# A change to a kernel

A Trainium2 kernel in raw Bass. Each change is traced through the code before it is run; then its result is given, and at the end why.

## The inputs

From the reference program:

~~~python
kernel_name = 'mk_decoder_postln_d1_seqx_r8_1fe567'
~~~

The reference program's inputs, by name, type and shape:

~~~text
x: float32 [32, 128, 128]
ctx_1024: float32 [32, 128, 128]
fside_BxS2_0: float32 [32, 128]
L0_attn_ln0_w: float32 [128]
L0_attn_ln0_b: float32 [128]
L0_attn_ln1_w: float32 [4, 128]
L0_attn_ln1_b: float32 [4, 128]
L0_attn_ln2_w: float32 [4, 128]
L0_attn_ln2_b: float32 [4, 128]
L0_attn_time_decay: float32 [4, 128]
L0_attn_time_first: float32 [4, 128]
L0_attn_tmk: float32 [4, 128]
L0_attn_tmv: float32 [4, 128]
L0_attn_tmr: float32 [4, 128]
L0_attn_Wk: float32 [4, 128, 128]
L0_attn_Wv: float32 [4, 128, 128]
L0_attn_Wr: float32 [4, 128, 128]
L0_attn_Wo: float32 [4, 128, 128]
L0_attn_cmk: float32 [4, 128]
L0_attn_cmr: float32 [4, 128]
L0_attn_Wck: float32 [4, 512, 128]
L0_attn_Wcv: float32 [4, 128, 512]
L0_attn_Wcr: float32 [4, 128, 128]
L0_xattn_Wq: float32 [128, 128]
L0_xattn_Wk: float32 [128, 128]
L0_xattn_Wv: float32 [128, 128]
L0_xattn_Wo: float32 [128, 128]
L0_ffn_router_W: float32 [2, 128, 6]
L0_ffn_router_b: float32 [2, 6]
L0_ffn_gate_bias: float32 [2, 6]
L0_ffn_exp_Wup: float32 [6, 128, 128]
L0_ffn_exp_bup: float32 [6, 128]
L0_ffn_exp_Wg: float32 [6, 128, 128]
L0_ffn_exp_bg: float32 [6, 128]
L0_ffn_exp_Wdown: float32 [6, 128, 128]
L0_ffn_exp_bdown: float32 [6, 128]
L0_ffn_share_Wup: float32 [128, 256]
L0_ffn_share_bup: float32 [256]
L0_ffn_share_Wg: float32 [128, 128]
L0_ffn_share_bg: float32 [128]
L0_ffn_share_Wdown: float32 [128, 128]
L0_ffn_share_bdown: float32 [128]
L0_ffn_norm_w: float32 [2, 128]
~~~

## The kernel

This version passes the check below. Parts that the changes do not touch are left out, as marked.

~~~python
from contextlib import ExitStack
import concourse.bass as bass
from concourse import mybir
P = 128
LAYERS = 4
ROWS = 4
N = ROWS * P
PAD = P + 1
STREAMS = 2
HEADS = 16
HEAD = P // HEADS
GROUPS = HEADS // 4
SPAN = P // 4
WINDOWS = 4 * (SPAN + HEAD)
EXPERTS = 6
SHARED = 2
ROUNDS = 2
FF = 4
EPS = 1e-5
# ... lines 20 to 32 left out
TURNS = ROUNDS * STREAMS * UNITS
ROW_LN0W, ROW_LN0B, ROW_NORM, ROW_RB, ROW_GB = 0, P, 2 * P, 4 * P, 4 * P + ROUNDS * EXPERTS
ROW_N = ROW_GB + ROUNDS * EXPERTS
WROWS = 2 * EXPERTS + SHARED
SIGNALS = [
    "x_loaded", "ctx_loaded", "bias_loaded", "stored",
    "var", "rstd", "xn", "xT", "h", "r_ready", "k_ready", "v_ready", "sr", "kp", "args",
    "decays", "den", "inv", "act_own", "rwkv", "wo", "mixed2", "kf", "relu", "squared", "cr", "sig", "cv", "x_new",
# ... lines 41 to 46 left out
ADDED = dict(
    {name: 16 for name in ("x_loaded", "ctx_loaded", "stored")}, bias_loaded=32,
    **{name: 2 * LAYERS + 2 + ROUNDS for name in ("var", "rstd")}, xn=2 * LAYERS + 2,
    **{name: 2 * LAYERS + 1 + ROUNDS for name in ("xT", "h")},
    **{name: LAYERS for name in ("r_ready", "k_ready", "v_ready", "sr", "kp", "den", "inv", "act_own", "rwkv", "wo",
                                 "mixed2", "cr", "sig", "cv")},
    **{name: 3 * LAYERS for name in ("args", "decays")},
# ... lines 54 to 57 left out
    **{name: ROUNDS for name in ("x_new", "gate", "gate_max", "gate_exp", "w_split", "wT", "wT_out", "z_done")},
    **{name: ROUNDS * UNITS for name in ("up", "h_out", "g_ready", "silu", "t_out", "z_part")},
    wb=ROUNDS * EXPERTS, next_var=2, next_rstd=2)
def past(name, p):
    return ADDED[name] * p
def turn(q):
    return q // (STREAMS * UNITS), q // UNITS % STREAMS, q % UNITS
def network(nc, xs, ctxT, biasT, bias_rows, wl, wx, we, wrout, vec, rows, bdown, const, dup, out):
    PAIRS = out.shape[0] // (ROWS * STREAMS)
    with ExitStack() as ctx:
# ... lines 68 to 75 left out
        WROUT = sb("WROUT", [P, ROUNDS * EXPERTS])
# ... lines 77 to 80 left out
        IDENT = CONST[:, 0:P]
# ... lines 82 to 99 left out
        xn = per_stream("xn", [P, ROWS, P])
# ... lines 101 to 117 left out
        mvar = per_stream("mvar", [P, ROWS, 2])
        veps = per_stream("veps", [P, ROWS])
        rstd = per_stream("rstd", [P, ROWS])
# ... lines 121 to 139 left out
        ps = [ctx.enter_context(nc.psum_tensor(f"ps{s}", [P, 4, N], F32)) for s in range(STREAMS)]
# ... lines 141 to 150 left out
        xa = xn
# ... lines 152 to 165 left out
        sig = {n: [ctx.enter_context(nc.semaphore(f"{n}{s}")) for s in range(STREAMS)] for n in SIGNALS}
        dve_own = [ctx.enter_context(nc.semaphore(f"dve_own{s}")) for s in range(STREAMS)]
        used = [q for pair in sig.values() for q in pair] + dve_own
        def slots(p):
            for k in range(1 if p else 0, 2 * LAYERS + 1):
                time_mix = (k % 2, k // 2) if k < 2 * LAYERS else None
                channel_mix = ((k - 1) % 2, (k - 1) // 2) if k else None
                yield time_mix, channel_mix
# ... lines 174 to 177 left out
        def done(s, ins):
            ins.then_inc(dve_own[s], 1)
            steps[s] += 1
            return steps[s]
        def ahead_stats(dve, s, src):
# ... lines 183 to 188 left out
            nc.vector.tensor_scalar(next_veps[s][:, :], next_mvar[s][:, :, 1], EPS, None, ALU.add).then_inc(
                sig["next_var"][s], 1)
        def ahead_norm(dve, s, nth=1):
            dve.wait_ge(sig["next_rstd"][s], nth)
            for b in range(ROWS):
                n = done(s, nc.vector.tensor_scalar(x1[s][:, b, :], x0[s][:, b, :], next_mvar[s][:, b, 0:1],
                                                    next_rstd[s][:, b:b + 1], ALU.subtract, ALU.mult))
            dve.wait_ge(dve_own[s], n)
            row = ROWB[:, ROW_LN0W:ROW_LN0W + P].unsqueeze(1).broadcast_to([P, ROWS, P])
            n = done(s, nc.vector.tensor_tensor(x1[s], x1[s], row, ALU.mult))
            dve.wait_ge(dve_own[s], n)
            row = ROWB[:, ROW_LN0B:ROW_LN0B + P].unsqueeze(1).broadcast_to([P, ROWS, P])
            n = done(s, nc.vector.tensor_tensor(x1[s], x1[s], row, ALU.add))
# ... lines 202 to 206 left out
        with nc.Block() as block:
# ... lines 208 to 240 left out
            def _(dve):
# ... lines 242 to 246 left out
                nc.vector.tensor_scalar(REST[:, :], VECS[:, VEC["tmk"]:VEC["tmk"] + 5 * LAYERS], -1.0, 1.0, ALU.mult,
                                        ALU.add).then_inc(setup["rest"], 1)
# ... lines 249 to 251 left out
                nc.vector.tensor_reduce(PLACE[:, :], IDENT.rearrange("p (a t d) -> p t a d", t=4, d=HEAD), AX.XY,
                                        ALU.add)
                nc.vector.tensor_copy(ONES2[:, :], CONST[:, P + 38:P + 39].broadcast_to([P, P]))
                nc.vector.tensor_copy(WSEL[:, :], CONST[0:WROWS, P + 40:P + 40 + EXPERTS])
                nc.vector.tensor_scalar(ZTOP[:, :], VECS[:, VEC["first"]:VEC["first"] + LAYERS], -1.0, TOP,
                                        ALU.mult, ALU.add)
# ... lines 258 to 261 left out
                for l in range(LAYERS):
                    nc.vector.tensor_scalar(WPAD[:, l, :], WPAD[:, l, :], NEGW[:, l:l + 1], None,
                                            ALU.subtract).then_inc(setup["consts"], 1)
# ... lines 265 to 290 left out
        with nc.Block() as block:
            both = range(STREAMS)
            @block.sync
            def _(sp):
                for p in range(PAIRS):
# ... lines 296 to 306 left out
                        sp.wait_ge(sig["cv"][s], past("cv", p + 1))
                        sp.dma_start(brow[s][:, :], bias_rows[:, first * P:first * P + N]).then_inc(
                            sig["bias_loaded"][s], 16)
                    if p < PAIRS - 1:
                        for s in both:
                            sp.wait_ge(sig["var"][s], past("var", p) + 2 * LAYERS)
                            load_x(sp, s, ROWS * (STREAMS * (p + 1) + s))
                    for s in both:
                        first = ROWS * (STREAMS * p + s)
                        sp.wait_ge(sig["xn"][s], past("xn", p + 1))
                        sp.dma_start(out[first:first + ROWS, :, :].rearrange("b t c -> t b c"), xn[s][:, :, :]
                                     ).then_inc(sig["stored"][s], 16)
                for s in both:
                    sp.wait_ge(sig["stored"][s], past("stored", PAIRS))
            @block.gpsimd
            def _(pool):
                for p in range(PAIRS):
                    order = []
                    for time_mix, channel_mix in slots(0):
                        order += [part[0] for part in (time_mix, channel_mix) if part]
                    seen = [0, 0]
                    def root(s):
                        seen[s] += 1
# ... lines 330 to 336 stand in the diff
                    if p < PAIRS - 1:
                        for s in both:
                            ahead_root(pool, s, past("next_var", p) + 1)
                    root(0)
                    if p < PAIRS - 1:
                        for s in both:
                            ahead_root(pool, s, past("next_var", p) + 2)
                    root(1)
# ... lines 345 to 350 stand in the diff
                for p in range(PAIRS):
                    def transposes(s, src, bank):
                        for b in range(ROWS):
                            last = nc.tensor.transpose(ps[s][:, bank, b * P:(b + 1) * P], src[s][:, b, :], IDENT)
                        return last
                    def token_major(s, src, w, bank, first=True, stop=True):
                        for b in range(ROWS):
                            last = nc.tensor.matmul(ps[s][:, bank, b * P:(b + 1) * P], src[:, b * P:(b + 1) * P], w,
                                                    start=first and b == 0, stop=stop, skip_group_check=True)
                        return last
                    def product(s, w, src, bank, start=True, stop=True):
                        return nc.tensor.matmul(ps[s][:, bank, :], w, src, start=start, stop=stop)
                    def shifted_product(s, l, i, which, bank):
                        into = ps[s][:, bank, :].rearrange("p (b t) -> p b t", t=P)
                        nc.tensor.matmul(into, W[:, LAYER_W * l + which, :], inner(hp[s]), start=True, stop=False)
                        return nc.tensor.matmul(into, WREST[:, l, i, :], before(hp[s]), start=False, stop=True)
                    def keep_turning(s, bank, count):
                        for _ in range(count):
                            nc.tensor.matmul(ps[s][:, bank, 0:P], IDENT, IDENT, start=True, stop=True)
                    def turned_rows(p, s, l):
                        if l:
                            pe.wait_ge(sig["xn"][s], past("xn", p) + 2 * l)
                        else:
# ... lines 374 to 376 left out
                        transposes(s, xn if l else first_xn, 0).then_inc(sig["xT"][s], 1)
# ... lines 378 to 404 left out
                    def turned(s):
                        pe.wait_ge(sig["xn"][s], past("xn", p) + 2 * LAYERS)
                        transposes(s, xn, 0).then_inc(sig["xT"][s], 1)
# ... lines 408 to 410 left out
                    def scores_by_query(s, b):
# ... lines 412 to 424 left out
                        for g in range(4):
                            part = slice(32 * g, 32 * g + 32)
                            last = nc.tensor.matmul(ps[s][:, g, :].rearrange("p (t k) -> p t k", t=4),
                                                    qn[s][part, toks], km[s][part, :, toks], start=False, stop=True,
                                                    skip_group_check=True)
                        last.then_inc(sig["s_ready"][s], 1)
                    def turn_maxima(s, b):
# ... lines 432 to 434 left out
                        keep_turning(s, 3, 3)
                    def scores_by_key(s, b):
# ... lines 437 to 439 left out
                            nc.tensor.matmul(ps[s][:, g, :], ONES2[parts, :],
                                             mT[s][parts, :, :].rearrange("p t q -> p (t q)"),
                                             start=True, stop=False, skip_group_check=True)
                        toks = slice(b * P, (b + 1) * P)
                        for t in range(4):
                            for g in range(4):
                                part = slice(32 * g, 32 * g + 32)
                                last = nc.tensor.matmul(ps[s][:, g, t * P:(t + 1) * P], km[s][part, t, toks],
                                                        qn[s][part, toks], start=False, stop=t == 3,
                                                        skip_group_check=True)
                        last.then_inc(sig["st_ready"][s], 1)
                    def weighted(s, b):
                        pe.wait_ge(sig["probs"][s], past("probs", p) + b + 1)
                        for t in range(4):
                            at = slice(SPAN * t, SPAN * (t + 1))
                            for g in range(4):
                                nc.tensor.matmul(ps[s][SPAN * g:SPAN * (g + 1), 0, 0:P], vz[s][:, 4 * b + g, at],
                                                 probs[s][:, g, t * P:(t + 1) * P], start=t == 0, stop=t == 3,
                                                 skip_group_check=True)
                            for g in range(4):
                                last = nc.tensor.matmul(ps[s][SPAN * g:SPAN * (g + 1), 0, P:2 * P], ow[:, at],
                                                        probs[s][:, g, t * P:(t + 1) * P], start=False, stop=t == 3,
                                                        skip_group_check=True)
                        last.then_inc(sig["pv"][s], 1)
                    for time_mix, channel_mix in slots(p):
                        if channel_mix and time_mix:
                            keep_turning(time_mix[0], 3, 22)
                        elif channel_mix:
                            keys_and_values(0)
                            keep_turning(1, 3, 12)
                        if time_mix:
                            s, l = time_mix
                            turned_rows(p, s, l)
                        if channel_mix:
                            c, m = channel_mix
                            v = LAYER_W * m
                            pe.wait_ge(sig["xn"][c], past("xn", p) + 2 * m + 1)
                            transposes(c, xn, 0).then_inc(sig["xT"][c], 1)
                            if not time_mix:
                                turned(0)
                        if time_mix:
                            key(p, s, l)
                            receptance(p, s, l)
                            value(p, s, l)
                        if not channel_mix:
                            keep_turning(s, 0, 32)
                        if channel_mix:
                            pe.wait_ge(sig["mixed2"][c], past("mixed2", p) + m + 1)
                            features(c, m, 0)
                        if channel_mix:
                            features(c, m, 1)
                        if channel_mix:
                            features(c, m, 2)
                            features(c, m, 3)
                            if not time_mix:
                                queries(0)
                            pe.wait_ge(sig["relu"][c], past("relu", p) + FF * m + 1)
                            for part, (rows, w_part) in enumerate(((inner(hp[c]), W[:, v + WCR, :]),
                                                                   (before(hp[c]), WREST[:, m, 3, :]))):
                                for b in range(ROWS):
                                    last = nc.tensor.matmul(ps[c][:, 0, b * P:(b + 1) * P], rows[:, b, :], w_part,
                                                            start=part == 0 and b == 0, stop=part == 1,
                                                            skip_group_check=True)
                            last.then_inc(sig["cr"][c], 1)
                            features_out(c, m, 0)
                            features_out(c, m, 1)
                            if not time_mix:
                                scores_by_query(0, 0)
                        if time_mix:
# ... lines 509 to 533 left out
                    keep_turning(0, 3, 8)
# ... lines 535 to 537 left out
                    def turned_tokens(s, j):
                        if j == 0:
                            pe.wait_ge(sig["xn"][s], past("xn", p) + 2 * LAYERS + 1)
                        else:
                            pe.wait_ge(sig["x_new"][s], past("x_new", p) + j)
                        transposes(s, x if j else xn, 0).then_inc(sig["xT"][s], 1)
# ... lines 544 to 557 left out
                    def router(s, j):
                        pe.wait_ge(sig["h"][s], past("h", p) + 2 * LAYERS + 2 + j)
                        for b in range(ROWS):
                            last = nc.tensor.matmul(ps[s][:, 2, b * EXPERTS:(b + 1) * EXPERTS],
# ... lines 562 to 564 left out
                        last.then_inc(sig["gate"][s], 1)
                    def turned_weights(s, j):
                        pe.wait_ge(sig["w_split"][s], past("w_split", p) + j + 1)
                        for b in range(ROWS):
                            last = nc.tensor.transpose(ps[s][0:WROWS, 2, b * P:(b + 1) * P], wts[s][:, b, :], IDENT)
                        last.then_inc(sig["wT"][s], 1)
# ... lines 571 to 578 left out
                    def down(q):
# ... lines 580 to 585 left out
                        for b in range(ROWS):
                            last = nc.tensor.matmul(ps[s][:, 3, b * P:(b + 1) * P],
                                                    wT[s][:, b * P:(b + 1) * P].bitcast(F32), BDOWN[:, :],
                                                    start=False, stop=True, skip_group_check=True)
                        last.then_inc(sig["z_done"][s], 1)
# ... lines 591 to 594 left out
                    for q in range(TURNS):
# ... lines 596 to 611 left out
                        elif p < PAIRS - 1:
# ... lines 613 to 619 left out
                    if p < PAIRS - 1:
                        keep_turning(0, 0, 8)
                        time_mixed(p + 1, 0, 0)
            @block.scalar
            def _(act):
                for p in range(PAIRS):
# ... lines 626 to 632 left out
                    def keys_kept(s):
                        act.wait_ge(sig["kT"][s], past("kT", p) + 1)
                        for t in range(4):
                            last = nc.scalar.activation(km[s][:, t, :], ps[s][:, 2, :], ACT.Identity,
                                                        scale=PLACE[:, t:t + 1])
                        last.then_inc(sig["k_kept"][s], 1)
# ... lines 639 to 659 left out
                    def decays(p, s, l):
                        nc.scalar.preload_act_table_set("natural_log_exp_and_others")
                        act.wait_ge(sig["args"][s], past("args", p) + 3 * l + 1)
                        nc.scalar.activation(inner(cc[s]), inner(cc[s]), ACT.Exp).then_inc(sig["decays"][s], 1)
                        act.wait_ge(sig["args"][s], past("args", p) + 3 * l + 2)
                        nc.scalar.activation(inner(aa[s]), inner(aa[s]), ACT.Exp, scale=-1.0).then_inc(
                            sig["decays"][s], 1)
                        act.wait_ge(sig["args"][s], past("args", p) + 3 * l + 3)
                        nc.scalar.activation(zz[s], zz[s], ACT.Exp, bias=vecs("first", l)).then_inc(
                            sig["decays"][s], 1)
# ... lines 670 to 683 left out
                    for time_mix, channel_mix in slots(p):
                        if time_mix:
                            s, l = time_mix
                            normed_h(p, s, l, 1)
                        if channel_mix:
                            c, m = channel_mix
                            normed_h(p, c, m, 2)
                            if not time_mix:
                                keys_kept(0)
                                tokens_kept(0)
                        if time_mix:
# ... lines 695 to 698 left out
                        if time_mix:
                            decays(p, s, l)
# ... lines 701 to 703 left out
                        if channel_mix:
                            relu(c, m, 2)
                            relu(c, m, 3)
                            if not time_mix:
# ... lines 708 to 710 left out
                            if not time_mix:
                                values_kept(0)
                        if time_mix:
# ... lines 714 to 767 left out
                        nc.scalar.activation(gt[s][:, :, :], gt[s][:, :, :], ACT.Exp).then_inc(sig["gate_exp"][s], 1)
                    def weights_out(s, j):
                        act.wait_ge(sig["wT"][s], past("wT", p) + j + 1)
                        nc.scalar.activation(wT[s], ps[s][0:WROWS, 2, :], ACT.Identity).then_inc(sig["wT_out"][s], 1)
                    turned_out(0, 0)
                    up_out(0)
                    for q in range(TURNS):
                        j, s, u = turn(q)
                        silu(q)
                        if q < TURNS - 1:
                            up_out(q + 1)
                        if q == 0:
                            weights_raised(0, 0)
                        if u == SHARED - 1:
                            weights_out(s, j)
                        if q < TURNS - UNITS:
                            later, other = j + s, 1 - s
                            if u == 4:
                                turned_out(other, later)
                            if u == 7:
                                weights_raised(other, later)
                        elif p < PAIRS - 1:
                            if u == 1:
                                normed_h(p + 1, 0, 0, 1)
                            if u == 3:
                                key_and_receptance(p + 1, 0, 0)
                    if p < PAIRS - 1:
                        decays(p + 1, 0, 0)
                        inverse_of(p + 1, 0, 0)
            @block.vector
            def _(dve):
                steps[:] = [0, 0]
                for p in range(PAIRS):
                    norms = [0, 0]
                    halves = [0, 0]
                    def need(s, n):
                        dve.wait_ge(dve_own[s], n)
                    def variances(s, src, eps, rms=False):
                        for b in range(ROWS):
                            n = done(s, nc.vector.bn_stats(stats[s][:, b, :], src[s][:, b, :]))
                        need(s, n)
                        for b in range(ROWS):
                            n = done(s, nc.vector.bn_aggr(mvar[s][:, b, :], stats[s][:, b, :]))
                        need(s, n)
                        if rms:
                            n = done(s, nc.vector.tensor_tensor(msq[s][:, :], mvar[s][:, :, 0], mvar[s][:, :, 0],
                                                                ALU.mult))
                            need(s, n)
                            nc.vector.scalar_tensor_tensor(veps[s][:, :], msq[s][:, :], eps, mvar[s][:, :, 1],
                                                           ALU.add, ALU.add).then_inc(sig["var"][s], 1)
                        else:
                            nc.vector.tensor_scalar(veps[s][:, :], mvar[s][:, :, 1], eps, None, ALU.add).then_inc(
                                sig["var"][s], 1)
                    def normed(s, dst, src):
                        norms[s] += 1
                        dve.wait_ge(sig["rstd"][s], past("rstd", p) + norms[s])
                        for b in range(ROWS):
                            last = nc.vector.tensor_scalar(dst[s][:, b, :], src[s][:, b, :], mvar[s][:, b, 0:1],
                                                           rstd[s][:, b:b + 1], ALU.subtract, ALU.mult)
                        return last
                    def vecs(name, l):
                        return VECS[:, VEC[name] + l:VEC[name] + l + 1]
                    def back(s, l, n):
                        dve.wait_ge(sig["h"][s], past("h", p) + 2 * l + n)
                        need(s, done(s, nc.vector.tensor_tensor(dh[s][:, :, :], inner(hp[s]), before(hp[s]),
                                                                ALU.subtract)))
                    def mix(s, l, dst, name):
                        return nc.vector.scalar_tensor_tensor(
                            dst[s][:, :].rearrange("p (b t) -> p b t", t=P), dh[s][:, :, :], vecs(name, l),
                            before(hp[s]), ALU.mult, ALU.add)
                    def bias_parts(s):
                        dve.wait_ge(sig["bias_loaded"][s], past("bias_loaded", p) + 32)
                        need(s, done(s, nc.vector.tensor_scalar(brow[s][:, :], brow[s][:, :], HEAD ** 0.5, None,
                                                                ALU.mult)))
                        need(s, done(s, nc.vector.tensor_copy(bhi[s][:, :], brow[s][:, :])))
                        need(s, done(s, nc.vector.tensor_scalar(bhi[s][:, :], bhi[s][:, :].bitcast(F32), PART, None,
                                                                ALU.mult)))
                        nc.vector.tensor_tensor(bsp[s][:, :], brow[s][:, :], bhi[s][:, :].bitcast(F32),
                                                ALU.subtract).then_inc(sig["bias_split"][s], 1)
# ... lines 847 to 851 left out
                    def maxima_to_blocks(s, b):
                        dve.wait_ge(sig["mT"][s], past("mT", p) + b + 1)
                        nc.vector.tensor_tensor(mT[s][:, :, :],
                                                ps[s][:, 0, 0:P].unsqueeze(1).broadcast_to([P, GROUPS, P]),
                                                NEGEYE.unsqueeze(2).broadcast_to([P, GROUPS, P]),
                                                ALU.mult).then_inc(sig["mT_out"][s], 1)
                    def first_normed(s):
                        for b in range(ROWS):
                            last = nc.vector.tensor_scalar(
                                first_xn[s][:, b, :], x1[s][:, b, :], next_mvar[s][:, b, 0:1],
                                next_rstd[s][:, b:b + 1], ALU.subtract, ALU.mult)
                        last.then_inc(sig["first_xn"][s], 1)
                    def arguments(p, s, l):
                        dve.wait_ge(sig["kp"][s], past("kp", p) + l + 1)
                        need(s, done(s, nc.vector.tensor_tensor_scan(flat(pp[s]), WPAD[:, l, :], flat(kp[s]), FAR,
                                                                     ALU.add, ALU.max)))
                        need(s, done(s, nc.vector.tensor_tensor(ee[s][:, :, :], inner(kp[s]), before(pp[s]),
                                                                ALU.subtract)))
                        nc.vector.tensor_scalar(inner(cc[s]), ee[s][:, :, :], NEGW[:, l:l + 1], 0.0, ALU.add,
                                                ALU.min).then_inc(sig["args"][s], 1)
                        nc.vector.tensor_scalar(inner(aa[s]), ee[s][:, :, :], NEGW[:, l:l + 1], 0.0, ALU.add,
# ... lines 873 to 875 left out
                    def numerators(p, s, l):
                        v = ps[s][:, 2, :].rearrange("p (b t) -> p b t", t=P)
                        dve.wait_ge(sig["v_ready"][s], past("v_ready", p) + l + 1)
                        dve.wait_ge(sig["decays"][s], past("decays", p) + 3 * l + 1)
                        n_cv = done(s, nc.vector.tensor_tensor(inner(cv[s]), inner(cc[s]), v, ALU.mult))
                        dve.wait_ge(sig["decays"][s], past("decays", p) + 3 * l + 2)
                        n_b = done(s, nc.vector.tensor_tensor_scan(flat(sbb[s]), flat(aa[s]), flat(cc[s]), 0.0,
                                                                   ALU.mult, ALU.add))
                        dve.wait_ge(sig["decays"][s], past("decays", p) + 3 * l + 3)
                        done(s, nc.vector.tensor_tensor(num[s][:, :, :], zz[s], v, ALU.mult))
                        need(s, n_b)
                        nc.vector.tensor_tensor(den[s][:, :, :], zz[s], before(sbb[s]), ALU.add).then_inc(
                            sig["den"][s], 1)
                        return n_cv
                    def gated(p, s, l, n_cv):
                        need(s, n_cv)
                        n_a = done(s, nc.vector.tensor_tensor_scan(flat(sa[s]), flat(aa[s]), flat(cv[s]), 0.0,
                                                                   ALU.mult, ALU.add))
                        need(s, n_a)
                        need(s, done(s, nc.vector.tensor_tensor(num[s][:, :, :], num[s][:, :, :], before(sa[s]),
                                                                ALU.add)))
                        dve.wait_ge(sig["sr"][s], past("sr", p) + l + 1)
                        rows = sr[s][:, :].rearrange("p (b t) -> p b t", t=P)
                        if p and (s, l) == (0, 0):
                            n_sr = done(s, nc.vector.scalar_tensor_tensor(
                                num[s][:, :, :], rows, 1.0, num[s][:, :, :], ALU.add, ALU.mult))
                        else:
                            n_sr = done(s, nc.vector.tensor_tensor(num[s][:, :, :], num[s][:, :, :], rows, ALU.mult))
                        dve.wait_ge(sig["inv"][s], past("inv", p) + l + 1)
                        need(s, n_sr)
                        nc.vector.tensor_tensor(num[s][:, :, :], num[s][:, :, :], den[s][:, :, :],
                                                ALU.mult).then_inc(sig["rwkv"][s], 1)
                    def rows_added(p, s, l):
                        dve.wait_ge(sig["wo"][s], past("wo", p) + l + 1)
                        rows = ps[s][:, 0, :].rearrange("p (b t) -> p b t", t=P)
                        if p and (s, l) == (0, 0):
                            need(s, done(s, nc.vector.scalar_tensor_tensor(x[s][:, :, :], rows, 0.5, x1[s], ALU.mult,
                                                                           ALU.add)))
                        else:
# ... lines 915 to 920 stand in the diff
                            if l:
                                normed(s, xn, x).then_inc(sig["xn"][s], 1)
                            elif p == 0:
                                first_normed(s)
                        if channel_mix:
                            c, m = channel_mix
# ... lines 927 to 932 stand in the diff
                            back(c, m, 2)
                            mix(c, m, mk, "cmk").then_inc(sig["mixed2"][c], 1)
                            if not time_mix:
# ... lines 936 to 941 stand in the diff
                        if channel_mix:
                            dve.wait_ge(sig["sig"][c], past("sig", p) + m + 1)
                            dve.wait_ge(sig["cv"][c], past("cv", p) + m + 1)
                            need(c, done(c, nc.vector.tensor_tensor(sr[c][:, :], sr[c][:, :], ps[c][:, 1, :],
                                                                    ALU.mult)))
                            need(c, done(c, nc.vector.tensor_tensor(
                                x[c][:, :, :], x[c][:, :, :], sr[c][:, :].rearrange("p (b t) -> p b t", t=P), ALU.add)))
                            if m == LAYERS - 1:
                                need(c, done(c, nc.vector.tensor_tensor(x[c][:, :, :], x[c][:, :, :], x0[c][:, :, :],
                                                                        ALU.add)))
                            variances(c, x, EPS)
                    maxima(0, 0)
                    normed(1, xa, x).then_inc(sig["xn"][1], 1)
                    maxima_to_blocks(0, 0)
                    bias_parts(1)
                    for b in range(ROWS):
                        if b:
                            maxima(0, b)
                            maxima_to_blocks(0, b)
                        maxima(1, b)
                        maxima_to_blocks(1, b)
                    def heads_divided(s):
                        dve.wait_ge(sig["inverse"][s], past("inverse", p) + 1)
                        nc.vector.tensor_tensor(hT[s], hT[s], inv[s], ALU.mult).then_inc(sig["divided"][s], 1)
                    def heads_added(s):
                        dve.wait_ge(sig["attn"][s], past("attn", p) + 1)
                        need(s, done(s, nc.vector.tensor_tensor(
                            x[s][:, :, :], xa[s][:, :, :], ps[s][:, 1, :].rearrange("p (b t) -> p b t", t=P), ALU.add)))
                        variances(s, x, EPS)
                    def routed(s, j):
# ... lines 972 to 976 left out
                        need(s, done(s, nc.vector.tensor_tensor(
                            gt[s][:, :, :], ps[s][:, 2, 0:ROWS * EXPERTS].rearrange("p (b e) -> p b e", e=EXPERTS),
                            rb, ALU.add)))
                        need(s, done(s, nc.vector.tensor_tensor(bi[s][:, :, :], gt[s][:, :, :], gb, ALU.add)))
# ... lines 981 to 988 left out
                        need(s, n)
                        lower = LOWER.unsqueeze(1).broadcast_to([P, ROWS, EXPERTS * EXPERTS])
                        need(s, done(s, nc.vector.tensor_tensor(cmp2[s][:, :, :], cmp2[s][:, :, :], lower,
                                                                ALU.mult)))
                        need(s, done(s, nc.vector.tensor_tensor(cmp1[s][:, :, :], cmp1[s][:, :, :],
                                                                cmp2[s][:, :, :], ALU.add)))
                        need(s, done(s, nc.vector.tensor_reduce(
                            rank[s][:, :, :].rearrange("p b e -> p (b e)"),
                            cmp1[s][:, :, :].rearrange("p b (e f) -> p (b e) f", f=EXPERTS), AX.X, ALU.add)))
                        need(s, done(s, nc.vector.tensor_scalar(rank[s][:, :, :], rank[s][:, :, :], 1.5, -1e30,
                                                                ALU.is_gt, ALU.mult)))
                        need(s, done(s, nc.vector.tensor_tensor(gt[s][:, :, :], gt[s][:, :, :], rank[s][:, :, :],
                                                                ALU.add)))
                        need(s, done(s, nc.vector.tensor_reduce(gmax[s][:, :], gt[s][:, :, :], AX.X, ALU.max)))
                        nc.vector.tensor_tensor(gt[s][:, :, :], gt[s][:, :, :],
                                                gmax[s][:, :].unsqueeze(2).broadcast_to([P, ROWS, EXPERTS]),
                                                ALU.subtract).then_inc(sig["gate_max"][s], 1)
                    def weighed(s, j):
                        dve.wait_ge(sig["gate_exp"][s], past("gate_exp", p) + j + 1)
                        need(s, done(s, nc.vector.tensor_reduce(gmax[s][:, :], gt[s][:, :, :], AX.X, ALU.add)))
                        need(s, done(s, nc.vector.reciprocal(gmax[s][:, :], gmax[s][:, :])))
                        need(s, done(s, nc.vector.tensor_tensor(
                            gt[s][:, :, :], gt[s][:, :, :],
                            gmax[s][:, :].unsqueeze(2).broadcast_to([P, ROWS, EXPERTS]), ALU.mult)))
                        need(s, done(s, nc.vector.tensor_copy(whi[s][:, :, :], gt[s][:, :, :])))
                        n1 = done(s, nc.vector.tensor_copy(wts[s][:, :, 0:EXPERTS], whi[s][:, :, :].bitcast(F32)))
                        need(s, n1)
                        nc.vector.tensor_tensor(wts[s][:, :, EXPERTS:2 * EXPERTS], gt[s][:, :, :],
                                                whi[s][:, :, :].bitcast(F32), ALU.subtract).then_inc(
                            sig["w_split"][s], 1)
                    def unit_out(q):
                        j, s, u = turn(q)
                        n = UNITS * j + u
                        dve.wait_ge(sig["silu"][s], past("silu", p) + n + 1)
                        if n > 1:
                            dve.wait_ge(sig["z_part"][s], past("z_part", p) + n - 1)
                        mul = nc.vector.tensor_tensor(t_e[s][u % 2], silu_e[s][u % 2], h_e[s][u % 2], ALU.mult)
                        if u < SHARED:
                            mul.then_inc(sig["t_out"][s], 1)
                            return
                        need(s, done(s, mul))
                        dve.wait_ge(sig["wb"][s], past("wb", p) + EXPERTS * j + u - SHARED + 1)
                        nc.vector.tensor_tensor(t_e[s][u % 2], t_e[s][u % 2], ps[s][:, 2, :], ALU.mult).then_inc(
                            sig["t_out"][s], 1)
                    def round_added(s, j):
                        dve.wait_ge(sig["z_done"][s], past("z_done", p) + j + 1)
                        need(s, done(s, nc.vector.tensor_tensor(
                            x[s][:, :, :], (x if j else xa)[s][:, :, :],
                            ps[s][:, 3, :].rearrange("p (b t) -> p b t", t=P), ALU.add)))
                        variances(s, x, RMS_EPS, rms=True)
                    def round_normed(s, j):
                        norms[s] += 1
                        dve.wait_ge(sig["rstd"][s], past("rstd", p) + norms[s])
                        for b in range(ROWS):
                            last = nc.vector.scalar_tensor_tensor(
# ... lines 1044 to 1067 stand in the diff
                            round_normed(other, phase // 3)
                        if u == 6 and later < ROUNDS:
# ... lines 1070 to 1078 stand in the diff
                                dve.wait_ge(sig["x_loaded"][0], past("x_loaded", p + 1))
                                ahead_stats(dve, 0, x0)
                            else:
                                dve.wait_ge(sig["x_loaded"][1], past("x_loaded", p + 1))
                                ahead_stats(dve, 1, x0)
                        if phase == 1:
                            if u in (3, 4):
                                ahead_norm(dve, u - 3, past("next_rstd", p) + 1)
                            if u in (5, 7):
                                ahead_stats(dve, u // 7, x1)
                        if phase == 2 and u in (3, 4):
                            dve.wait_ge(sig["next_rstd"][u - 3], past("next_rstd", p + 1))
# ... lines 1091 to 1112 stand in the diff
    import concourse.bacc as bacc
    from concourse import mybir as mb
    from concourse.bass_utils import run_bass_kernel_spmd
    a = {k: np.asarray(v) for k, v in inputs.items()}
    r = {k[8:]: v for k, v in a.items() if k.startswith("L0_attn_")}
    t = {k[9:]: v for k, v in a.items() if k.startswith("L0_xattn_")}
    f = {k[7:]: v for k, v in a.items() if k.startswith("L0_ffn_")}
    def chunks(w):
        return [w[:, i:i + P] for i in range(0, w.shape[1], P)]
    wl = []
    for l in range(LAYERS):
        wl += [r[n][l].T for n in ("Wr", "Wk", "Wv", "Wo")] + [r["Wcr"][l].T] + chunks(r["Wck"][l].T)
        wl += [r["Wcv"][l].T[i:i + P] for i in range(0, FF * P, P)]
    wo = np.zeros((2, P, P), np.float32)
    for h in range(HEADS):
        g, place = h % 4, h // 4
        at = 64 * (g % 2) + HEAD * place
        wo[g // 2, at:at + HEAD] = t["Wo"].T[HEAD * h:HEAD * (h + 1)]
    wx = [t[n].T for n in ("Wq", "Wk", "Wv")] + list(wo)
    we = chunks(f["share_Wup"]) + list(f["exp_Wup"]) + [f["share_Wg"]] * SHARED + list(f["exp_Wg"])
    we += [f["share_Wdown"]] * SHARED + list(f["exp_Wdown"])
    vec = [r[n].T for n in ("ln1_w", "ln1_b", "ln2_w", "ln2_b", "time_decay", "time_first", "tmk", "tmv", "tmr",
                            "cmk", "cmr")]
# ... lines 1136 to 1171 left out
~~~

## The check

Each version is built for the chip and then run in the instruction-level simulator with its race detector on. The run must end, and the outputs must be finite and agree with the reference within bounds. A version can fail by a data race, a semaphore race, a deadlock, NaN or inf, wrong values, a read of memory that it has not written, or a refusal by the build. The simulator fills memory that was never written with NaN and refuses most reads of bytes that still belong to an earlier tile.

## Change 1, to the kernel above

~~~diff
--- before.py
+++ after.py
@@ -330,7 +330,8 @@
                         pool.wait_ge(sig["var"][s], past("var", p) + seen[s])
                         nc.gpsimd.tensor_tensor(rstd[s][:, :], veps[s][:, :], HALF[:, :], ALU.pow).then_inc(
                             sig["rstd"][s], 1)
-                    for s in order:
+                    seen[:] = [1 if p else 0, 0]
+                    for s in order[1 if p else 0:]:
                         root(s)
                     for s in both:
                         root(s)
@@ -345,6 +346,8 @@
                     root(0)
                     root(0)
                     root(1)
+                    if p < PAIRS - 1:
+                        root(0)
                     root(1)
             @block.tensor
             def _(pe):
@@ -915,6 +918,17 @@
                             need(s, done(s, nc.vector.tensor_tensor(
                                 x[s][:, :, :], x[s][:, :, :] if l else x1[s], rows, ALU.add)))
                         variances(s, x, EPS)
+                    def rounds_joined(s, p):
+                        dve.wait_ge(sig["x_new"][s], past("x_new", p) + ROUNDS)
+                        need(s, done(s, nc.vector.tensor_tensor(x[s][:, :, :], x[s][:, :, :], xa[s][:, :, :],
+                                                                ALU.add)))
+                        variances(s, x, EPS)
+                    def rows_out(s, p):
+                        dve.wait_ge(sig["rstd"][s], past("rstd", p + 1))
+                        for b in range(ROWS):
+                            last = nc.vector.tensor_scalar(xn[s][:, b, :], x[s][:, b, :], mvar[s][:, b, 0:1],
+                                                           rstd[s][:, b:b + 1], ALU.subtract, ALU.mult)
+                        last.then_inc(sig["xn"][s], 1)
                     for time_mix, channel_mix in slots(p):
                         if time_mix:
                             s, l = time_mix
@@ -927,6 +941,8 @@
                             if p and m == 0:
                                 dve.wait_ge(sig["stored"][c], past("stored", p))
                             normed(c, xn, x).then_inc(sig["xn"][c], 1)
+                            if p and (c, m) == (0, 0):
+                                rounds_joined(1, p - 1)
                             if not time_mix:
                                 normed(0, xa, x).then_inc(sig["xn"][0], 1)
                         if channel_mix:
@@ -936,6 +952,9 @@
                                 bias_parts(0)
                         if time_mix:
                             arguments(p, s, l)
+                            if p and (s, l) == (1, 0):
+                                rows_out(1, p - 1)
+                                dve.wait_ge(sig["xn"][1], past("xn", p))
                             gated(p, s, l, numerators(p, s, l))
                         if time_mix:
                             rows_added(p, s, l)
@@ -1044,24 +1063,21 @@
                                 x[s][:, b, :], x[s][:, b, :], rstd[s][:, b:b + 1],
                                 ROWB[:, ROW_NORM + j * P:ROW_NORM + (j + 1) * P], ALU.mult, ALU.mult)
                         last.then_inc(sig["x_new"][s], 1)
-                    def rounds_joined(s):
-                        dve.wait_ge(sig["x_new"][s], past("x_new", p) + ROUNDS)
-                        need(s, done(s, nc.vector.tensor_tensor(x[s][:, :, :], x[s][:, :, :], xa[s][:, :, :],
-                                                                ALU.add)))
-                        variances(s, x, EPS)
                     heads_divided(0)
                     heads_added(0)
                     normed(0, xa, x).then_inc(sig["xn"][0], 1)
                     heads_divided(1)
                     routed(0, 0)
-                    heads_added(1)
-                    normed(1, xa, x).then_inc(sig["xn"][1], 1)
                     for q in range(TURNS):
                         j, s, u = turn(q)
                         phase, later, other = q // UNITS, j + s, 1 - s
                         unit_out(q)
                         if u == 0:
                             weighed(s, j)
+                        if q == 1:
+                            heads_added(1)
+                        if q == 2:
+                            normed(1, xa, x).then_inc(sig["xn"][1], 1)
                         if phase and u == 1:
                             round_added(other, phase // 3)
                         if phase and u == 2:
@@ -1070,9 +1086,9 @@
                             routed(other, later)
                         if p == PAIRS - 1:
                             if (phase, u) == (3, 3):
-                                rounds_joined(0)
+                                rounds_joined(0, p)
                             if (phase, u) == (3, 5):
-                                normed(0, xn, x).then_inc(sig["xn"][0], 1)
+                                rows_out(0, p)
                             continue
                         if phase == 0 and u in (3, 4):
                             if u == 3:
@@ -1091,22 +1107,23 @@
                             first_normed(u - 3)
                         if phase == 3:
                             if u == 3:
-                                rounds_joined(0)
+                                rounds_joined(0, p)
                             if u == 4:
                                 arguments(p + 1, 0, 0)
                             if u == 5:
-                                normed(0, xn, x).then_inc(sig["xn"][0], 1)
+                                rows_out(0, p)
                     if p < PAIRS - 1:
                         n_cv = numerators(p + 1, 0, 0)
-                    round_added(1, 1)
                     if p < PAIRS - 1:
                         gated(p + 1, 0, 0, n_cv)
+                    round_added(1, 1)
                     round_normed(1, 1)
-                    rounds_joined(1)
                     if p < PAIRS - 1:
                         dve.wait_ge(sig["xn"][0], past("xn", p + 1))
                         rows_added(p + 1, 0, 0)
-                    normed(1, xn, x).then_inc(sig["xn"][1], 1)
+                    else:
+                        rounds_joined(1, p)
+                        rows_out(1, p)
         nc.all_engine_barrier(sems_to_clear=range(used[0].num, used[-1].num + 1))
 def kernel(**inputs):
     import numpy as np
~~~

### Trace

1. The hunks, in order.
 - Pool start: `seen[:] = [1 if p else 0, 0]` and `order[1 if p else 0:]`. This touches `var`, `rstd`, `veps`.
 - Pool end: an extra `root(0)` between the last two `root(1)` when `p < PAIRS - 1`.
 - Vector helpers: `rounds_joined(s, p)` takes its pair as an argument. `rows_out(s, p)` is new and touches `x`, `xn`, `mvar`, `rstd`.
 - Slot loop, channel mix: `rounds_joined(1, p - 1)` at `(c, m) == (0, 0)`.
 - Slot loop, time mix: `rows_out(1, p - 1)` and a wait on `xn[1]` at `(1, 0)`.
 - `heads_added(1)` and its `normed` move to `q == 1` and `q == 2` (`ps[1]` bank 1, `attn`, `xn[1]`).
 - `normed(0, xn, x)` becomes `rows_out(0, p)` in phase 3.
 - Tail: `gated` moves before `round_added(1, 1)`; stream 1's join stays only in the last pair.

2. Pool counts. `slots(0)` gives order 0, 1, 0, 0, 1, 1, 0, ..., 1: eight of each stream. Adding `for s in both` makes 9 and 9. The tail in pair 0 is root(0), root(1), root(0), root(0), root(1), then the new root(0), then root(1). Stream 0 then has 13 and stream 1 has 12. `ADDED["var"]` is 2*4+2+2 = 12, so the thirteenth waits for var[0] >= 13, which is the first increment of pair 1. In pair 1 `seen` starts at [1, 0] and `order[1:]` begins with 1, so root(1) waits for 13 and the next root(0) for 12+2. No root is lost or doubled. In the last pair the extra one is absent: the totals are 12 and 12.

3. Does the Vector queue produce `var` in that order? At the end of pair 0 it issues joined(0) at phase 3 u 3, then `round_added(1, 1)`, then `rows_added(1, 0, 0)`. Pool's tail takes root(0), root(1), root(0) for these. Next comes pair 1, slot k=1, with time mix (1,0) and channel mix (0,0). `normed(0, xn, x)` waits for rstd[0] >= 13, which the extra root(0) already serves. Only then does `rounds_joined(1, 0)` raise var[1] to 12, for Pool's last root(1). With the old order, that root(0) would have been stuck behind root(1); the new position avoids that cycle.

4. `rows_out(1, p - 1)` in pair 1 waits `past("rstd", p)` = 12 on rstd[1]. Pool reaches 12 after step 3's root(1). The thirteenth needs `rows_added(1, 1, 0)`, which comes later on Vector, so no later value of `rstd[1]` can overwrite the one being read. `norms` is not advanced by `rows_out`; the next `normed(1, ...)` waits for 12+1, the correct count.

5. Do x[1] and xa[1] survive until the deferred join? `xa = xn`, so the join needs xn[1] as written by `normed(1, xa, x)` at q=2. Between that and k=1 of the next pair, the printed writers are `first_normed`, which writes `first_xn`, and the round functions, which write x[1]. `rows_added(p, 1, 0)` writes x[1] only after `rows_out`. With l = 0, the PE turns `first_xn` rather than xn. The values are intact.

6. Same-engine hazards. The Trainium skill says of VectorE that its DRAIN does not make a same-engine read after write safe, so every hand-over needs a wait or an explicit drain. `rounds_joined` waits `x_new` before reading x, `need`s its sum, and `variances` `need`s the statistics and then signals `var`. `rows_out` follows through `rstd`. After it, `dve.wait_ge(sig["xn"][1], past("xn", p))` waits for its last instruction before `rows_added` can overwrite x[1] and mvar[1]. The `xn` total is 10 per pair: 7 in the layers, 8 after `normed(1, xa, x)`, 9 after the attention, 10 from `rows_out`. The wait is for exactly 10p, and only this queue increments it.

7. Stream 0 at the tail: `dve.wait_ge(sig["xn"][0], past("xn", p + 1))` precedes `rows_added(p + 1, 0, 0)`, which covers the reads that `rows_out(0, p)` made of x[0], mvar[0] and rstd[0]. The extra root(0) writes `rstd[0]` only after that `rows_added` has raised `var`. Closed.

8. Stores. SP waits xn[0], stores, then waits xn[1], stores. Vector in k=1 waits `stored[0]` at `past("stored", p)`; SP issues that store without needing xn[1]. Vector in k=2 waits `stored[1]` before `normed(1, xn, x)`, and xn[1] reached 10p in k=1. `load_x` for this pair was issued before the stores. No cycle appears; a later bias load is behind the store but is only wanted near the end of the slots.

9. The moved `heads_added(1)`. Can `unit_out(0)`, `weighed(0, 0)` or `unit_out(1)` need stream 1? They wait silu[0], z_part[0] and gate_exp[0]. The PE's turn loop is partly left out, so where it waits xn[1] >= 9 is not printed. In phases 1 and 2 the same loop receives its next rows from `round_added` at u 1 and `round_normed` at u 2, each after `unit_out`. The moved calls take exactly those places in phase 0. Scalar's `turned_out(other, later)` stands at u 4 and Vector's `routed(other, later)` at u 6, both after them. `turned_tokens(1, 0)` waits for xn[1] = 9, so its transposes wait for the read of ps[1] bank 1.

10. Pool with the move: root(1) for heads_added now completes at q=1, while `ahead_stats(dve, 0, x0)` is at q=3 and feeds the ahead roots that follow. `normed` at q=2 waits for rstd[1] = 9. The order matches.

11. Tail reorder. `gated(p + 1, 0, 0)` needs sr[0], decays and inv[0]. Scalar issues `decays` and `inverse_of` after its turn loop, and `den` comes from `numerators` just above. Nothing printed there needs `round_added(1, 1)`. Its `z_done` comes from the PE before `time_mixed(p + 1, 0, 0)`, which in turn needs the now earlier `rwkv`. `wo` then serves `rows_added`. No circular wait.

12. Names and operands. `rounds_joined` and `rows_out` are defined in the pair loop before the slot loop, and their `p` is a parameter. `rows_out` repeats the operands of `normed`, with [P, 1] fp32 scalars in SBUF, all starting at partition 0. The last pair runs the `else` branch, so every store receives its tenth `xn`.

13. Weighing: the riskiest new access is the deferred overwrite of xn[1] and x[1] across the pair boundary, and `dve.wait_ge(sig["xn"][1], past("xn", p))` closes its reuse, with `stored[1]` closing the next. The one residue is the unprinted PE position in step 9, whose phase pattern supports the move. The forecast is a pass.

Verdict before the run: it passes the check (chance of passing: 84 in 100).

### Result

The version failed with a data race.

~~~text
PsumBankConflict: PSUM bank conflict (core 0): PE WRITE(ps1) and the earlier DVE READ(ps1) both use PSUM bank 7, partitions 0-31, and nothing orders them: the earlier instruction is DVE instruction #754 and engine PE is only synchronized with DVE instructions through #753.
Prior Instruction I-10658 : DVE TensorTensor wait:S[z_done1]>=2 out=[dt.float32@x1_set:[[512, 128], [1, 512]]] in=[dt.float32@x1_set:[[512, 128], [1, 512]], dt.float32@ps1_set+1536:[[2048, 128], [1, 512]]] op=AluOpType.add  update:S[dve_own1]++1
Current Instruction I-2267 :  PE Matmult out=[dt.float32@ps1_set+1536:[[2048, 128], [1, 128]]] in=[dt.float32@CONST_set:[[192, 128], [1, 128]], dt.float32@CONST_set:[[192, 128], [1, 128]]] start_tensor_calc=True stop_tensor_calc=True tile_size=(128, 128) tile_position=(0, 0) 
~~~

## Trying a fix

The PE write is one of the IDENT products of `keep_turning(time_mix[0], 3, 22)`: slot (1, 0) of pair 1 fills `ps[1]` bank 3, bank 7 in the message. The DVE read, I-10658 with its wait for `z_done1` >= 2, is the sum in `round_added(1, 1)` of pair 0. These products wait for nothing themselves. Formerly `round_added(1, 1)` preceded `gated(p + 1, 0, 0)`, so the `rwkv` that the PE likely awaits in `time_mixed` covered the read. Moving `round_added` below `gated` leaves PE synchronized only through #753. Step 11 looked for cycles and missed this lost order. A PE wait for that round's `var[1]`, the eleventh of 12, supplies it while keeping `gated` early, and covers later bank 3 writes of that slot.

~~~diff
--- before.py
+++ after.py
@@ -467,4 +467,6 @@
                     for time_mix, channel_mix in slots(p):
                         if channel_mix and time_mix:
+                            if p and time_mix == (1, 0):
+                                pe.wait_ge(sig["var"][1], past("var", p) - 1)
                             keep_turning(time_mix[0], 3, 22)
                         elif channel_mix:
~~~

`variances` raises `var[1]` to `past("var", p) - 1` only after the bank 3 sum, so the wait orders the products behind the read. The twelfth increment follows the eleventh through `rstd` and `x_new`, so the count is not racy. `round_added(1, 1)` needs `z_done` from PE work issued earlier, so no cycle is expected. The remaining risk is a second access, in the left-out lines of pair 1, that relied on the old tail order. Chance of passing: 84 in 100.

The patched version passed the check.

The run confirms that the wait for `var[1]` orders the filler after the bank 3 read, and that no second fault shows in the check; it was not run on a chip. The patch cures the fault. It gives up the overlap of the slot's PE work with `round_added(1, 1)`, and, as the signal ends `variances`, also with its statistics. By the printed order the Vector instruction just before the sum, #753 in the message, is `gated`'s last product, which raises `rwkv`. That fits `rwkv` as the earlier fence, but the PE line that waits for it is left out.

## Why change 1 failed

The page "PSUM — Partial Sum Buffer" of the Trainium skill gives the rule: two engines must be kept apart by bank and quadrant. Before the change, the `need` on the sum in `round_added(1, 1)` stood ahead of `gated`'s `rwkv` increment, which likely fenced the filler. On a chip (not run) an overlap raises `PSUM_COLLISION` with wrong read data, and the filler can also overwrite sums not yet read.

The trace in hindsight. Step 11 is where the trace stopped short: "Nothing printed there needs `round_added(1, 1)`." That holds for the inputs of `gated`, but the step asked only whether the moved `gated` needed the block it overtook and whether the waits made a circle, not which PE write was fenced by that block coming first. The wait-free `keep_turning(time_mix[0], 3, 22)` and the `ps[s][:, 3, :]` read in `round_added` are both printed and name the same bank. No step visited that filler.

Step 9 lists a wait for `z_part[0]` that `unit_out` makes only for `n > 1`, so not for units 0 and 1; the slip changes nothing here. Its last sentence is true but narrow: the transposes of `turned_tokens` do wait for the read of `ps[1]` bank 1, yet they write bank 0, and the step does not list the PE writes to bank 1 itself. Step 13 ranked the SBUF reuse of `xn[1]` and `x[1]` as riskiest, called the PE position of step 9 the one residue, and so missed the PSUM reuse. The counts of 13 and 12 roots, and of ten `xn` increments per pair, recount correctly, and the patched version passes with them.

To carry over. When a block that accesses PSUM is moved behind a signalling instruction on the same engine, list every later access by another engine to that bank and quadrant, wait-free filler matmuls included, and check which signal still orders it after the block's access.
